# Layer-3 aggregation moved to split float32r matmuls, with attention buffers moved into the early-freed SBUF region

A Trainium2 kernel in raw Bass, reviewed for correctness before it was run.

## The reference

~~~python
import numpy as np
import jax
import jax.numpy as jnp
def _softmax(x, axis=-1):
    return jax.nn.softmax(x, axis=axis)
def _gelu(x):
    return jax.nn.gelu(x, approximate=True)
def _silu(x):
    return jax.nn.silu(x)
def _sigmoid(x):
    return jax.nn.sigmoid(x)
def _layernorm(x, axis=-1, eps=1e-05):
    m = jnp.mean(x, axis=axis, keepdims=True)
    v = jnp.var(x, axis=axis, keepdims=True)
    return (x - m) / jnp.sqrt(v + eps)
def _scatter_add(tgt, idx, src, axis=0):
    return tgt.at[idx].add(src)
def _segment_sum(src, seg, n):
    return jax.ops.segment_sum(src, seg, n)
kernel_name = 'mk_gnn_preln_d4_gnn_r32_900d8f'
def setup_inputs(seed: int=0):
    np.random.seed(seed)
    _w = jnp.asarray
    def _rec_inputs():
        import jax
        import jax.numpy as jnp
        _gk = jax.random.key(seed)
        x = -0.0002928 + 1 * jax.random.normal(jax.random.fold_in(_gk, 1), (256, 512), jnp.float32)
        _s = jax.random.randint(jax.random.fold_in(_gk, 2), (2048,), 0, 256, jnp.int32)
        _d = jax.random.randint(jax.random.fold_in(_gk, 3), (2048,), 0, 256, jnp.int32)
        _loop = jnp.arange(256, dtype=jnp.int32)
        src = jnp.concatenate([_s, _d, _loop])
        dst = jnp.concatenate([_d, _s, _loop])
        _o = jnp.argsort(dst, stable=True)
        src = src[_o]
        dst = dst[_o]
        edge_weight = jax.random.uniform(jax.random.fold_in(_gk, 13), (4352,), jnp.float32, 0.0, 0.999994)
        return (x, src, dst, edge_weight)
    x, src, dst, edge_weight = _rec_inputs()
    def _L0_gnn_setup():
        import jax, jax.numpy as jnp
        import numpy as np
        N = 256
        D = 512
        E = 8192
        STEPS = 3
        key = jax.random.key(seed)
        k1, k2, k3 = jax.random.split(key, 3)
        x = jax.random.normal(k1, (N, D), dtype=jnp.float32)
        edge_index = jax.random.randint(k2, (2, E), 0, N, dtype=jnp.int32)
        W = jax.random.normal(k3, (D, D), dtype=jnp.float32) / np.sqrt(D)
        b = jnp.zeros((D,), dtype=jnp.float32)
        diffusion_weights = jnp.ones((STEPS + 1,), dtype=jnp.float32) / (STEPS + 1)
        return {'x': x, 'edge_index': edge_index, 'W': W, 'b': b, 'diffusion_weights': diffusion_weights}
    _L0_gnn_all = _L0_gnn_setup()
    _L0_gnn_in = {k: v for k, v in _L0_gnn_all.items() if k in ('W', 'b', 'diffusion_weights')}
    del _L0_gnn_all
    def _L1_gnn_setup():
        import jax, jax.numpy as jnp
        import numpy as np
        N, E, H, D_IN, D_PRIME = (50000, 25000, 8, 512, 64)
        def _segment_softmax(scores, seg, num_segments):
            smax = jax.ops.segment_max(scores, seg, num_segments=num_segments)
            ex = jnp.exp(scores - smax[seg])
            denom = jax.ops.segment_sum(ex, seg, num_segments=num_segments)
            return ex / denom[seg]
        key = jax.random.key(seed)
        ks = jax.random.split(key, 6)
        x = jax.random.normal(ks[0], (N, D_IN), dtype=jnp.float32)
        edge_index = jax.random.randint(ks[1], (2, E), 0, N)
        Ws = jax.random.normal(ks[2], (H, D_IN, D_PRIME), dtype=jnp.float32) * 0.05
        Wb = jax.random.normal(ks[3], (H, D_PRIME), dtype=jnp.float32) * 0.05
        a_w = jax.random.normal(ks[4], (H, 2 * D_PRIME), dtype=jnp.float32) * 0.05
        a_b = jax.random.normal(ks[5], (H,), dtype=jnp.float32) * 0.05
        return dict(x=x, edge_index=edge_index, Ws=Ws, Wb=Wb, a_w=a_w, a_b=a_b)
    _L1_gnn_all = _L1_gnn_setup()
    _L1_gnn_in = {k: v for k, v in _L1_gnn_all.items() if k in ('Ws', 'Wb', 'a_w', 'a_b')}
    del _L1_gnn_all
    def _L2_gnn_setup():
        import jax, jax.numpy as jnp
        import numpy as np
        N_NODES = 50000
        N_EDGES = 25000
        D_IN = 512
        D_OUT = 512
        EPS = 1e-05
        key = jax.random.key(seed)
        k1, k2, k3, k4, k5 = jax.random.split(key, 5)
        x = jax.random.normal(k1, (N_NODES, D_IN), dtype=jnp.float32)
        edge_index = jax.random.randint(k2, (2, N_EDGES), 0, N_NODES, dtype=jnp.int64)
        s = 1.0 / np.sqrt(D_IN)
        W_l = jax.random.uniform(k3, (D_OUT, D_IN), jnp.float32, -s, s)
        b_l = jnp.zeros((D_OUT,), jnp.float32)
        W_r = jax.random.uniform(k4, (D_OUT, D_IN), jnp.float32, -s, s)
        gamma = jnp.ones((D_OUT,), jnp.float32)
        beta = jnp.zeros((D_OUT,), jnp.float32)
        return {'x': x, 'edge_index': edge_index, 'W_l': W_l, 'b_l': b_l, 'W_r': W_r, 'gamma': gamma, 'beta': beta}
    _L2_gnn_all = _L2_gnn_setup()
    _L2_gnn_in = {k: v for k, v in _L2_gnn_all.items() if k in ('W_l', 'b_l', 'W_r', 'gamma', 'beta')}
    del _L2_gnn_all
    def _L3_gnn_setup():
        import jax, jax.numpy as jnp
        import numpy as np
        N_NODES = 625
        N_EDGES = 5000
        N_IN = 512
        N_OUT = 512
        key = jax.random.key(seed)
        k1, k2, k3, k4, k5 = jax.random.split(key, 5)
        x = jax.random.normal(k1, (N_NODES, N_IN), dtype=jnp.float32)
        vals = jax.random.uniform(k2, (N_EDGES,), dtype=jnp.float32)
        bound = 1.0 / np.sqrt(N_IN)
        weight = jax.random.uniform(k3, (N_OUT, N_IN), minval=-bound, maxval=bound, dtype=jnp.float32)
        row = jax.random.randint(k4, (N_EDGES,), 0, N_NODES, dtype=jnp.int32)
        col = jax.random.randint(k5, (N_EDGES,), 0, N_NODES, dtype=jnp.int32)
        return {'x': x, 'vals': vals, 'weight': weight, 'row': row, 'col': col}
    _L3_gnn_all = _L3_gnn_setup()
    _L3_gnn_in = {k: v for k, v in _L3_gnn_all.items() if k in ('weight',)}
    del _L3_gnn_all
    return {'x': x, 'src': src, 'dst': dst, 'edge_weight': edge_weight, 'L0_gnn_W': _L0_gnn_in['W'], 'L0_gnn_b': _L0_gnn_in['b'], 'L0_gnn_diffusion_weights': _L0_gnn_in['diffusion_weights'], 'L1_gnn_Ws': _L1_gnn_in['Ws'], 'L1_gnn_Wb': _L1_gnn_in['Wb'], 'L1_gnn_a_w': _L1_gnn_in['a_w'], 'L1_gnn_a_b': _L1_gnn_in['a_b'], 'L2_gnn_W_l': _L2_gnn_in['W_l'], 'L2_gnn_b_l': _L2_gnn_in['b_l'], 'L2_gnn_W_r': _L2_gnn_in['W_r'], 'L2_gnn_gamma': _L2_gnn_in['gamma'], 'L2_gnn_beta': _L2_gnn_in['beta'], 'L3_gnn_weight': _L3_gnn_in['weight']}
def reference(x, src, dst, edge_weight, L0_gnn_W, L0_gnn_b, L0_gnn_diffusion_weights, L1_gnn_Ws, L1_gnn_Wb, L1_gnn_a_w, L1_gnn_a_b, L2_gnn_W_l, L2_gnn_b_l, L2_gnn_W_r, L2_gnn_gamma, L2_gnn_beta, L3_gnn_weight):
    import jax
    import jax.numpy as jnp
    def _L0_gnn_ref(x, edge_index, W, b, diffusion_weights):
        import jax, jax.numpy as jnp
        import numpy as np
        N = 256
        D = 512
        E = 8192
        STEPS = 3
        h = x @ W + b
        row, col = (edge_index[0], edge_index[1])
        adj = jnp.zeros((N, N), dtype=h.dtype)
        adj = adj.at[row, col].set(1.0)
        adj = adj.at[col, row].set(1.0)
        adj = adj + jnp.eye(N, dtype=h.dtype)
        row_sum = adj.sum(axis=1, keepdims=True)
        adj = adj / jnp.maximum(row_sum, 1.0)
        out = diffusion_weights[0] * h
        cur = h
        for i in range(STEPS):
            cur = adj @ cur
            out = out + diffusion_weights[i + 1] * cur
        return jax.nn.relu(out)
    def _L1_gnn_ref(x, edge_index, Ws, Wb, a_w, a_b):
        import jax, jax.numpy as jnp
        import numpy as np
        N, E, H, D_IN, D_PRIME = (50000, 25000, 8, 512, 64)
        def _segment_softmax(scores, seg, num_segments):
            smax = jax.ops.segment_max(scores, seg, num_segments=num_segments)
            ex = jnp.exp(scores - smax[seg])
            denom = jax.ops.segment_sum(ex, seg, num_segments=num_segments)
            return ex / denom[seg]
        v_src, v_tgt = (edge_index[0], edge_index[1])
        n = x.shape[0]
        outs = []
        for h in range(Ws.shape[0]):
            Wx = x @ Ws[h] + Wb[h]
            d = Wx.shape[-1]
            s = Wx[v_tgt] @ a_w[h, :d] + Wx[v_src] @ a_w[h, d:] + a_b[h]
            s = jax.nn.leaky_relu(s, negative_slope=0.2)
            alpha = _segment_softmax(s, v_tgt, n)
            outs.append(jax.ops.segment_sum(alpha[:, None] * Wx[v_src], v_tgt, num_segments=n))
        return jnp.stack(outs, axis=1).reshape(n, -1)
    def _L2_gnn_ref(x, edge_index, W_l, b_l, W_r, gamma, beta):
        import jax, jax.numpy as jnp
        import numpy as np
        N_NODES = 50000
        N_EDGES = 25000
        D_IN = 512
        D_OUT = 512
        EPS = 1e-05
        N = x.shape[0]
        src = edge_index[0]
        dst = edge_index[1]
        agg = jax.ops.segment_sum(x[src], dst, num_segments=N)
        deg = jax.ops.segment_sum(jnp.ones_like(dst, jnp.float32), dst, num_segments=N)
        mean_nb = agg / jnp.maximum(deg, 1.0)[:, None]
        h = mean_nb @ W_l.T + b_l + x @ W_r.T
        h = jax.nn.relu(h)
        mu = jnp.mean(h, axis=0)
        var = jnp.mean((h - mu) ** 2, axis=0)
        out = (h - mu) * jax.lax.rsqrt(var + EPS) * gamma + beta
        return out
    def _L3_gnn_ref(x, vals, weight, row, col):
        import jax, jax.numpy as jnp
        import numpy as np
        N_NODES = 625
        N_EDGES = 5000
        N_IN = 512
        N_OUT = 512
        n = x.shape[0]
        msgs = x[col] * vals[:, None]
        agg = jax.ops.segment_sum(msgs, row, num_segments=n)
        return jnp.einsum('nd,od->no', agg, weight)
    edge_index = jnp.stack([src, dst])
    h = jnp.maximum(_layernorm(x, axis=-1), 0.0)
    x = x + _L0_gnn_ref(h, edge_index, L0_gnn_W, L0_gnn_b, L0_gnn_diffusion_weights)
    h = jnp.maximum(_layernorm(x, axis=-1), 0.0)
    x = x + _L1_gnn_ref(h, edge_index, L1_gnn_Ws, L1_gnn_Wb, L1_gnn_a_w, L1_gnn_a_b)
    h = jnp.maximum(_layernorm(x, axis=-1), 0.0)
    x = x + _L2_gnn_ref(h, edge_index, L2_gnn_W_l, L2_gnn_b_l, L2_gnn_W_r, L2_gnn_gamma, L2_gnn_beta)
    h = jnp.maximum(_layernorm(x, axis=-1), 0.0)
    x = x + _L3_gnn_ref(h, edge_weight, L3_gnn_weight, src, dst)
    return x
_drawn_inputs = setup_inputs
def setup_inputs(seed=0):
    import zlib
    import numpy as np
    out = dict(_drawn_inputs(seed))
    spreads = {'L0_gnn_b': (0.0, 0.1),
     'L0_gnn_diffusion_weights': (0.25, 0.6),
     'L2_gnn_b_l': (0.0, 0.1),
     'L2_gnn_gamma': (1.0, 0.2),
     'L2_gnn_beta': (0.0, 0.1)}
    factors = {'L1_gnn_a_b': 8.0}
    for name, (base, spread) in spreads.items():
        noise = np.random.default_rng([zlib.crc32(name.encode()), seed]).standard_normal(out[name].shape)
        drawn = base * np.exp(spread * noise) if base else spread * noise
        out[name] = jnp.asarray(drawn.astype(out[name].dtype))
    for name, factor in factors.items():
        out[name] = (out[name] * factor).astype(out[name].dtype)
    return out
~~~

## The kernel before

This version passed the check below.

Parts that the change does not touch are left out, as marked.

~~~python
from contextlib import ExitStack
import concourse.bass as bass
from concourse import mybir
ALU = mybir.AluOpType
ACT = mybir.ActivationFunctionType
F32 = mybir.dt.float32
BF16 = mybir.dt.bfloat16
F32R = mybir.dt.float32r
I32 = mybir.dt.int32
P = 128
EPS = 1e-5
SLOPE = 0.2
STEEP = 4.0
NO_EDGE = -1e30
FLOOR = -1e29
TINY = 1e-30
def gnn_program(nc: bass.Bass, x, edges, edge_w, w0, ws, wl_T, wr_T, w3_T, rows, cols, out):
    N, D = x.shape
    E = edge_w.shape[0] * edge_w.shape[1]
    H, DP = 8, 64
    NT = N // P
    KT = D // P
    ET = E // P
    PAIRS = ET // 2
    CHUNKS = [(0, 1), (1, 5), (5, 9), (9, 12), (12, PAIRS)]
    HALF = H // 2
    ZB = 4
    PIECES = [(0, 0, D, 6), (1, 0, D // 2, 7), (1, D // 2, D, 0)]
    CGB = 0
    with ExitStack() as ctx:
        def sb(name, shape, dt=F32, stack=ctx):
            return stack.enter_context(nc.sbuf_tensor(name, shape, dt))
        sems = {}
        def sem(name):
            sems[name] = ctx.enter_context(nc.semaphore(name))
            return sems[name]
        with ExitStack() as early:
            w0_s = sb("w_l0", [P, KT, D], stack=early)
            prod_s = sb("prod", [P, KT, D], stack=early)
            hwb = sb("hwb", [P, NT, D], stack=early)
            wx = sb("wx", [P, NT, H, DP], stack=early)
        wl_low, wl_high = (sb(f"wl_{part}", [P, KT, D], F32R) for part in ("low", "high"))
        wl_part = [wl_high, wl_low]
        agg2T_part = [sb(f"agg2T_{part}", [P, KT, N], F32R) for part in ("high", "low")]
        edges_i = sb("edges_i", [P, 2, ET], I32)
        edges_bf = sb("edges_bf", [P, 2, ET], BF16)
        ew = sb("ew", [P, ET])
        ew_rest = sb("ew_rest", [P, ET])
        ew_part = sb("ew_part", [P, 2, ET], BF16)
        ew_lo32 = sb("ew_lo32", [P, ET])
        node_id = sb("node_id", [P, N, 2], BF16)
        src_hot = sb("src_hot", [P, PAIRS, N, 2], BF16)
        dst_hot = sb("dst_hot", [P, PAIRS, N, 2], BF16)
        src_w = [src_hot] + [sb(f"src_w{i}", [P, PAIRS, N, 2], BF16) for i in (1, 2)]
        xs = [sb(f"x{i}", [P, NT, D]) for i in range(2)]
        xs = [xs[i % 2] for i in range(5)]
        hs = [sb(f"h{i}", [P, NT, D]) for i in range(2)]
        hs = [hs[i % 2] for i in range(4)]
        ws_s, wl_s, w3_s = (sb(f"w_{n}", [P, KT, D]) for n in ("l1", "l2l", "l3"))
        wr_s = ws_s
        w_part = [sb(f"w_{part}", [P, KT, D], F32R) for part in ("high", "low")]
        xT_part = [sb(f"xT_{part}", [P, KT, N], F32R) for part in ("high", "low")]
        THREE = ((0, 0), (0, 1), (1, 0))
        rows_s = sb("rows_s", [P, rows.shape[1]])
        cols_s = sb("cols_s", [P, cols.shape[1]])
        b0_b = rows_s[:, 0:D]
        wb_b = rows_s[:, D:2 * D]
        dw_b = rows_s[:, 2 * D:2 * D + 4]
        ab_b = rows_s[:, 2 * D + 4:2 * D + 4 + H]
        beta_b = rows_s[:, 2 * D + 4 + H:3 * D + 4 + H]
        a_b = rows_s[:, 3 * D + 4 + H:5 * D + 4 + H].rearrange("p (j n) -> p j n", j=2)
        ident = sb("ident", [P, P])
        eye = sb("eye", [P, NT, N])
        probs = sb("probs", [P, H, NT, N])
        eye_w = {i: probs[:, i - 1] for i in (1, 2)}
        eps_s = sb("eps_s", [P, 1])
        warm = sb("warm", [P, 1])
        prod = [prod_s[:, :, :], probs[:, 4:8].rearrange("p h t n -> p h (t n)")]
        mask = sb("mask", [P, NT, N])
        prod_b = [hs[1][:, 0, :], mask[:].rearrange("p t n -> p (t n)")]
        v_s = sb("v_s", [P, KT + 1, 2, H])
        v_part = [sb(f"v_{part}", [P, KT + 1, 2 * H], F32R) for part in ("high", "low")]
        zeros = sb("zeros", [P, D], BF16)
        wb_part = [sb(f"wb_{part}", [1, D], F32R) for part in ("high", "low")]
        ones_r = sb("ones_r", [1, N], F32R)
        ident_r = sb("ident_r", [16, 16], F32R)
        cnt = sb("cnt", [P, NT, N])
        cnt_T = sb("cnt_T", [P, NT, N])
        sym = probs[:, 2]
        poly = [probs[:, 3], wx[:].rearrange("p t h d -> p (t h d)")[:, 0:NT * N].rearrange("p (t n) -> p t n", t=NT), probs[:, 3]]
        cnt_mean = eye
        weighted_T = cnt_T
        rsum = sb("rsum", [P, NT])
        dinv = sb("dinv", [P, NT])
        dinv_w3 = sb("dinv_w3", [P, NT])
        rsum_w0 = sb("rsum_w0", [P, NT])
        deg = sb("deg", [P, NT])
        deg1 = sb("deg1", [P, NT])
        rdeg = sb("rdeg", [P, NT])
        sum0 = sb("sum0", [P, NT])
        nmean0 = sb("nmean0", [P, NT])
        sq0 = sb("sq0", [P, NT])
        sum_a = sb("sum_a", [P, 4, 2])
        nmean_a = sb("nmean_a", [P, 4, 2])
        sq_a = sb("sq_a", [P, 4])
        bst = sb("bst", [P, 4, NT, 6])
        bmv = sb("bmv", [P, 4, NT, 2])
        sd = sb("sd", [P, 4, NT])
        rs = sb("rs", [P, 4, NT])
        nmr = sb("nmr", [P, 4, NT])
        tu = sb("tu", [P, NT, 2, H])
        tuT = [sb(f"tuT_{part}", [16, N], F32R) for part in ("high", "low")]
        zmax = sb("zmax", [P, NT, H])
        top = sb("top", [P, NT, H])
        smax = sb("smax", [P, NT, H])
        shift = sb("shift", [P, NT, H])
        t4 = sb("t4", [P, NT, H])
        nt = sb("nt", [P, H])
        z_s, term = ([buf[:, i].rearrange("p (t n) -> p t n", t=NT) for i in range(ZB)] for buf in (prod[0], w0_s))
        den = sb("den", [P, NT, H])
        rden = sb("rden", [P, NT, H])
        r_s = probs[:, 0:2].rearrange("p h t n -> p (h t) n")
        y_s = probs[:, 2:4].rearrange("p h t n -> p (h t) n")
        bn6 = sb("bn6", [P, KT, 6])
        bn2 = sb("bn2", [P, KT, 2])
        bn_sd = sb("bn_sd", [P, KT])
        bn_rs = sb("bn_rs", [P, KT])
        bn_sc = sb("bn_sc", [P, KT])
        bank = [ctx.enter_context(nc.psum_tensor(f"bank{i}", [P, 512], F32)) for i in range(8)]
        def halves(b):
            return bank[b][:, :].rearrange("p (a n) -> p a n", a=2)
        UB = (4, 5, 1, 0)
        TU = 0
        MIX = 4
        ATT = ((4, 5), (0, 1))
        BY_DVE = (5,)
        TB = (3, 6, 7)
        for name in ("ld_edges", "ld_ew", "ld_x0", "ld_x1", "ld_w0", "ld_ws", "ld_wl", "ld_wr", "ld_w3", "ld_rows",
                     "ld_cols", "node_ids", "ident_ok", "eye_ok", "eye_w_ok", "x2_beta", "identr_ok", "prod_ok",
                     "halved_ok", "zero_ok", "ew_ok", "hot_ok", "srcw0_ok", "counted", "srcw1_ok", "srcw2_ok",
                     "counts_pe", "cnt_act", "cntT_pe", "cntT_ok", "sym_ok", "dinv_ok", "rsum_ok", "y2s_ok", "poly0_ok",
                     "prod1_pe", "poly1_ok", "prod2_pe", "poly2_ok", "mask_ok", "rdeg_ok", "rdegb_pe", "cntmean_ok",
                     "h0T_pe", "h0T_hi", "h0T_lo", "hw_pe", "hwb_ok", "mix_pe", "mixrelu_ok", "sum0_ok", "nmean0_ok",
                     "sq0_ok", "v_ok", "vb_ok", "h1T_pe", "h1T_hi", "h1T_lo", "ws_hi", "ws_lo", "wr_hi", "wr_lo",
                     "w3_hi", "w3_lo", "l2r_pe", "v_hi", "v_lo", "tu_pe", "tu_ok", "tuT_pe", "tuT_ok", "tuT_lo",
                     "ones_ok", "wb_hi", "wb_lo", "w0_hi", "w0_lo", "zeros_ok", "ub_pe", "zmax_ok", "top_ok", "smax_ok",
                     "shift_ok", "wx_pe", "wx_ok", "relu4_ok", "steep_dve", "nt_ok", "shift1_ok", "t4_ok", "leaky_ok",
                     "exp_ok", "term_ok", "termT_pe", "probs_act", "probs_dve", "att_pe", "scaled_ok", "x2_ok", "h2T_pe",
                     "h2T_hi", "h2T_lo", "agg2_pe", "agg2_hi", "agg2_lo", "wl_hi", "wl_lo", "l2_pe", "relu_ok", "bn_ok",
                     "bnsd_ok", "y_ok", "yT_pe", "weighed_pe", "wT_ok", "agg3_pe", "agg3_hi", "agg3_lo", "l3_pe", "x_ok",
                     "warm_ok", "stored", "dve_own", "pool_own"):
            sem(name)
        for layer in range(4):
            for name in ("sd", "nmr", "h_act", "h_dve") + (("mv",) if layer else ()) + (("sum", "nmean", "sq") if layer else ()):
                sem(f"ln{layer}_{name}")
        S = sems
        block = ctx.enter_context(nc.Block())
        @block.sync
        def _(sp):
            sp.dma_start(edges_i[:], edges).then_inc(S["ld_edges"], 16)
            sp.dma_start(ew[:], edge_w).then_inc(S["ld_ew"], 16)
            sp.dma_start(xs[0][:, 0, :], x[0:P, :]).then_inc(S["ld_x0"], 16)
            sp.dma_start(xs[0][:, 1, :], x[P:N, :]).then_inc(S["ld_x1"], 16)
            sp.dma_start(w0_s[:], w0.rearrange("(k p) n -> p k n", p=P)).then_inc(S["ld_w0"], 16)
            sp.dma_start(rows_s[:], rows.broadcast_to([P, rows.shape[1]])).then_inc(S["ld_rows"], 16)
            sp.dma_start(cols_s[:], cols).then_inc(S["ld_cols"], 16)
            for dst, src, name in ((ws_s, ws, "ld_ws"), (wl_s, wl_T, "ld_wl"), (w3_s, w3_T, "ld_w3"), (wr_s, wr_T, "ld_wr")):
                if name == "ld_wr":
                    sp.wait_ge(S["ws_lo"], 1)
                sp.dma_start(dst[:], src.rearrange("(k p) n -> p k n", p=P)).then_inc(S[name], 16)
            for i, (t, a, b, _) in enumerate(PIECES):
                sp.wait_ge(S["x_ok"], i + 1)
                sp.dma_start(out[t * P:(t + 1) * P, a:b], xs[4][:, t, a:b]).then_inc(S["stored"], 16)
            sp.wait_ge(S["stored"], 16 * len(PIECES))
        @block.gpsimd
        def _(pool):
            nc.gpsimd.memset(eps_s[:], EPS).then_inc(S["zero_ok"], 1)
            nc.gpsimd.iota(node_id[:], pattern=[[1, N], [0, 2]], base=0, channel_multiplier=0,
                           allow_small_or_imprecise_dtypes=True).then_inc(S["node_ids"], 1)
            nc.gpsimd.memset(ident[:], 0.0).then_inc(S["pool_own"], 1)
            nc.gpsimd.memset(eye[:], 0.0).then_inc(S["pool_own"], 1)
# ... lines 182 to 184 left out
            pool.wait_ge(S["ew_ok"], 1)
            nc.gpsimd.tensor_tensor(ew_rest[:], ew[:], ew_part[:, 0, :], ALU.subtract).then_inc(S["pool_own"], 1)
            pool.wait_ge(S["pool_own"], 3)
            nc.gpsimd.tensor_copy(ew_part[:, 1, :], ew_rest[:]).then_inc(S["ew_ok"], 1)
            pool.wait_ge(S["ew_ok"], 2)
            nc.gpsimd.tensor_tensor(ew_lo32[:], ew_rest[:], ew_part[:, 1, :], ALU.subtract).then_inc(S["ew_ok"], 1)
            pool.wait_ge(S["ew_ok"], 3)
            nc.gpsimd.affine_select(out=ident[:], in_=ident[:], compare_op=ALU.not_equal, fill=1.0, base=0,
# ... lines 193 to 221 left out
            def low_weights(raw, high_ok, low_ok, steps=1):
                pool.wait_ge(S[high_ok], steps)
                nc.gpsimd.tensor_tensor(w_part[1][:], raw[:], w_part[0][:].bitcast(F32), ALU.subtract).then_inc(S[low_ok], 1)
                pool.wait_ge(S[low_ok], 1)
            pool.wait_ge(S["wb_hi"], 1)
            nc.gpsimd.tensor_tensor(wb_part[1][:], wb_b[0:1], wb_part[0][:].bitcast(F32), ALU.subtract).then_inc(S["wb_lo"], 1)
            pool.wait_ge(S["wb_lo"], 1)
            low_weights(ws_s, "ws_hi", "ws_lo")
# ... lines 230 to 238 left out
            pool.wait_ge(S["wl_hi"], KT)
            nc.gpsimd.tensor_tensor(wl_part[1][:], wl_s[:], wl_part[0][:].bitcast(F32), ALU.subtract).then_inc(S["wl_lo"], 1)
            pool.wait_ge(S["wl_lo"], 1)
            for t, name in enumerate(("ln2_h_act", "ln2_h_dve")):
# ... lines 243 to 248 left out
        def _(act):
# ... lines 250 to 279 left out
            for t in range(NT):
                act.wait_ge(S[f"ld_x{t}"], 16)
                nc.scalar.activation(hs[0][:, t, :], xs[0][:, t, :], ACT.Identity, accum_out=sum0[:, t:t + 1]).then_inc(S["sum0_ok"], 1)
            act.wait_ge(S["sum0_ok"], NT)
            nc.scalar.mul(nmean0[:], sum0[:], -1.0 / D).then_inc(S["nmean0_ok"], 1)
# ... lines 285 to 295 left out
            act.wait_ge(S["ld_w0"], 16)
            nc.scalar.copy(w_part[0][:], w0_s[:]).then_inc(S["w0_hi"], 1)
            for j in range(2):
                act.wait_ge(S["h0T_pe"], j + 1)
                nc.scalar.copy(xT_part[0][:, 2 * j:2 * j + 2, :], halves(4 + j)).then_inc(S["h0T_hi"], 1)
            for t in range(NT):
                act.wait_ge(S["counts_pe"], t + 1)
                nc.scalar.copy(cnt[:, t, :], bank[t][:, 0:N]).then_inc(S["cnt_act"], 1)
            act.wait_ge(S["ld_rows"], 16)
            act.wait_ge(S["eye_ok"], 1)
# ... lines 306 to 309 left out
            act.wait_ge(S["ld_rows"], 16)
            nc.scalar.copy(wb_part[0][:], wb_b[0:1]).then_inc(S["wb_hi"], 1)
            act.wait_ge(S["ld_ws"], 16)
            act.wait_ge(S["hw_pe"], NT)
            nc.scalar.copy(w_part[0][:], ws_s[:]).then_inc(S["ws_hi"], 1)
            act.wait_ge(S["dinv_ok"], 1)
            for t in range(NT):
# ... lines 317 to 320 left out
            for j in range(2):
                act.wait_ge(S["h1T_pe"], j + 1)
                nc.scalar.activation(xT_part[0][:, 2 * j:2 * j + 2, :], halves(4 + j), ACT.Relu).then_inc(S["h1T_hi"], 1)
            nc.scalar.activation(warm[:], eps_s[:], ACT.Exp).then_inc(S["warm_ok"], 1)
            act.wait_ge(S["tuT_pe"], 1)
            nc.scalar.copy(tuT[0][:], bank[3][0:2 * H, 0:N]).then_inc(S["tuT_ok"], 1)
            def steep_side(h):
                act.wait_ge(S["zmax_ok"], NT * h + 1)
# ... lines 329 to 340 left out
            def sources_first(h):
                act.wait_ge(S["termT_pe"], h + 1)
                nc.scalar.copy(probs[:, h], halves(TB[h % len(TB)])).then_inc(S["probs_act"], 1)
            def split_wl(a, b):
                act.wait_ge(S["leaky_ok"], H)
                act.wait_ge(S["ld_wl"], 16)
                for k in range(a, b):
                    nc.scalar.copy(wl_part[0][:, k], wl_s[:, k]).then_inc(S["wl_hi"], 1)
            def split_wr(a, b):
                act.wait_ge(S["ld_wr"], 16)
                act.wait_ge(S["wx_pe"], NT)
                for k in range(a, b):
                    nc.scalar.copy(w_part[0][:, k], wr_s[:, k]).then_inc(S["wr_hi"], 1)
            act.wait_ge(S["t4_ok"], 1)
            steep_side(0)
            steep_side(1)
            def project_1_out(t):
                act.wait_ge(S["wx_pe"], t + 1)
                nc.scalar.copy(wx[:, t].rearrange("p h d -> p (h d)"), bank[6 + t][:]).then_inc(S["wx_ok"], 1)
            for h in range(H):
                if h + 2 < H:
# ... lines 362 to 365 left out
                if h == H - 1:
                    split_wr(0, 2)
                if h and h - 1 not in BY_DVE:
                    sources_first(h - 1)
            split_wr(2, 3)
# ... lines 371 to 374 left out
            layernorm_act(2)
            split_wl(0, 1)
            for j in range(2):
                act.wait_ge(S["h2T_pe"], j + 1)
                nc.scalar.copy(xT_part[0][:, 2 * j:2 * j + 2, :], halves(4 + j)).then_inc(S["h2T_hi"], 1)
            for j in range(2):
                split_wl(2 * j + 1, min(2 * j + 3, KT))
                act.wait_ge(S["agg2_pe"], j + 1)
                nc.scalar.copy(agg2T_part[0][:, 2 * j:2 * j + 2, :], halves(j)).then_inc(S["agg2_hi"], 1)
            weight_low(4)
            for m in range(KT):
                act.wait_ge(S["l2_pe"], m + 1)
                nc.scalar.activation(r_s[:, m, :], bank[4 + m][:, 0:N], ACT.Relu,
                                     bias=cols_s[:, CGB + m:CGB + m + 1]).then_inc(S["relu_ok"], 1)
                act.wait_ge(S["bn_ok"], m + 1)
                nc.scalar.activation(bn_sd[:, m:m + 1], bn2[:, m, 1:2], ACT.Sqrt, bias=eps_s[:, 0:1]).then_inc(S["bnsd_ok"], 1)
            act.wait_ge(S["ld_w3"], 16)
            act.wait_ge(S["l2r_pe"], 1)
            nc.scalar.copy(w_part[0][:], w3_s[:]).then_inc(S["w3_hi"], 1)
            first_deviation(3)
            layernorm_act(3)
            act.wait_ge(S["weighed_pe"], 1)
            nc.scalar.copy(weighted_T[:], halves(2)).then_inc(S["wT_ok"], 1)
            for j in range(2):
                act.wait_ge(S["agg3_pe"], j + 1)
                nc.scalar.copy(xT_part[0][:, 2 * j:2 * j + 2, :], halves(4 + j)).then_inc(S["agg3_hi"], 1)
        @block.vector
        def _(dve):
            own = [0]
            def then(ins):
                own[0] += 1
                ins.then_inc(S["dve_own"], 1)
                dve.wait_ge(S["dve_own"], own[0])
            def layernorm_dve(layer, relu=True):
                then(nc.vector.bn_stats(bst[:, layer, 1, :], xs[layer][:, 1, :]))
                nc.vector.bn_aggr(bmv[:, layer, 1, :], bst[:, layer, 1, :]).then_inc(S[f"ln{layer}_mv"], 1)
                dve.wait_ge(S[f"ln{layer}_sd"], 1)
                then(nc.vector.reciprocal(rs[:, layer, 0:1], sd[:, layer, 0:1]))
                last = (None, 0, 1, 0)[layer]
                nc.vector.tensor_tensor(nmr[:, layer, 0:1], nmean_a[:, layer, last:last + 1], rs[:, layer, 0:1], ALU.mult
                                        ).then_inc(S[f"ln{layer}_nmr"], 1)
                dve.wait_ge(S[f"ln{layer}_sd"], 2)
                then(nc.vector.reciprocal(rs[:, layer, 1:2], sd[:, layer, 1:2]))
                shifted = nc.vector.tensor_scalar(hs[layer][:, 1, :], xs[layer][:, 1, :], bmv[:, layer, 1, 0:1], rs[:, layer, 1:2],
                                                  ALU.subtract, ALU.mult)
                if not relu:
                    shifted.then_inc(S[f"ln{layer}_h_dve"], 1)
                    return
                then(shifted)
                nc.vector.tensor_scalar(hs[layer][:, 1, :], hs[layer][:, 1, :], 0.0, None, ALU.max).then_inc(S[f"ln{layer}_h_dve"], 1)
            def one_hot(hot, which, c):
                a, b = CHUNKS[c]
# ... lines 427 to 451 left out
            dve.wait_ge(S["w0_hi"], 1)
            nc.vector.tensor_tensor(w_part[1][:], w0_s[:], w_part[0][:].bitcast(F32), ALU.subtract).then_inc(S["w0_lo"], 1)
            dve.wait_ge(S["ew_ok"], 1)
            weight_high(0)
            for j in range(2):
                dve.wait_ge(S["h0T_hi"], j + 1)
                nc.vector.tensor_tensor(xT_part[1][:, 2 * j:2 * j + 2, :], halves(4 + j), xT_part[0][:, 2 * j:2 * j + 2, :].bitcast(F32),
                                        ALU.subtract).then_inc(S["h0T_lo"], 1)
            def score_vectors(j):
                if j:
# ... lines 462 to 473 left out
            for t in range(NT):
                nc.vector.tensor_tensor(sym[:, t, :], cnt[:, t, :], halves(3)[:, t, :], ALU.add).then_inc(S["cntT_ok"], 1)
            for t in range(NT):
                dve.wait_ge(S["cntT_ok"], t + 1)
# ... lines 478 to 480 left out
            dve.wait_ge(S["ld_rows"], 16)
            nc.vector.tensor_scalar(rsum[:], rsum[:], 1.0, None, ALU.max).then_inc(S["rsum_ok"], 1)
            dve.wait_ge(S["rsum_ok"], 1)
            nc.vector.reciprocal(dinv[:], rsum[:]).then_inc(S["dinv_ok"], 1)
# ... lines 485 to 487 left out
            for t in range(NT):
                nc.vector.scalar_tensor_tensor(out=poly[0][:, t, :], in0=sym[:, t, :], scalar=dinv_w3[:, t:t + 1], in1=eye_w[2][:, t, :],
                                               op0=ALU.mult, op1=ALU.add).then_inc(S["poly0_ok"], 1)
            nc.vector.tensor_scalar(rsum_w0[:], rsum[:], dw_b[:, 0:1], None, ALU.mult).then_inc(S["y2s_ok"], 1)
            for t in range(NT):
                nc.vector.tensor_scalar(cnt_T[:, t, :], halves(3)[:, t, :], 1.0, 0.0, ALU.mult, ALU.add,
# ... lines 494 to 513 left out
            dve.wait_ge(S["zeros_ok"], 1)
            nc.vector.tensor_scalar(ones_r[:], zeros[0:1, 0:N], 1.0, None, ALU.add).then_inc(S["ones_ok"], 1)
            dve.wait_ge(S["hw_pe"], 2)
            nc.vector.tensor_tensor(hwb[:, 1, :], bank[7][:], b0_b, ALU.add).then_inc(S["hwb_ok"], 1)
# ... lines 518 to 531 left out
            dve.wait_ge(S["v_hi"], 1)
            nc.vector.tensor_tensor(v_part[1][:], v_f, v_part[0][:].bitcast(F32), ALU.subtract).then_inc(S["v_lo"], 1)
            for j in range(2):
                dve.wait_ge(S["h1T_hi"], j + 1)
                nc.vector.scalar_tensor_tensor(out=xT_part[1][:, 2 * j:2 * j + 2, :], in0=halves(4 + j), scalar=0.0,
                                               in1=xT_part[0][:, 2 * j:2 * j + 2, :].bitcast(F32), op0=ALU.max, op1=ALU.subtract).then_inc(S["h1T_lo"], 1)
            weight_high(2)
            dve.wait_ge(S["cntT_ok"], 2 * NT)
            nc.vector.tensor_scalar(mask[:], cnt_T[:], 0.0, NO_EDGE, ALU.is_equal, ALU.mult).then_inc(S["mask_ok"], 1)
            dve.wait_ge(S["tuT_ok"], 1)
            nc.vector.tensor_tensor(tuT[1][:], bank[3][0:2 * H, 0:N], tuT[0][:].bitcast(F32), ALU.subtract).then_inc(S["tuT_lo"], 1)
            dve.wait_ge(S["rdegb_pe"], 1)
            dve.wait_ge(S["eye_w_ok"], 2)
# ... lines 545 to 547 left out
            def masked_source(h, dt):
# ... lines 549 to 552 left out
                nc.vector.tensor_tensor_reduce(
                    out=z_s[h % ZB][:, dt, :], in0=halves(UB[h // 2])[:, h % 2, :], in1=mask[:, dt, :], scale=1.0, scalar=FLOOR,
                    op0=ALU.add, op1=ALU.max, accum_out=zmax[:, dt, h:h + 1]).then_inc(S["zmax_ok"], 1)
            def steep_side(h):
                if h >= ZB:
# ... lines 558 to 561 left out
            def shifts(g):
# ... lines 563 to 567 left out
                nc.vector.scalar_tensor_tensor(out=smax[:, :, hh], in0=top[:, :, hh], scalar=SLOPE, in1=top[:, :, hh],
                                               op0=ALU.mult, op1=ALU.max).then_inc(S["smax_ok"], 1)
                dve.wait_ge(S["smax_ok"], g + 1)
                nc.vector.tensor_tensor(shift[:, 1, hh], t_v[:, 1], smax[:, 1, hh], ALU.subtract).then_inc(S["shift1_ok"], 1)
                nc.vector.scalar_tensor_tensor(out=shift[:, 0, hh], in0=t_v[:, 0], scalar=SLOPE, in1=smax[:, 0, hh],
                                               op0=ALU.mult, op1=ALU.subtract).then_inc(S["shift_ok"], 1)
            def times_counts(h, dt):
                if dt == 0:
# ... lines 576 to 600 left out
            for h in range(2):
                for dt in range(NT):
                    masked_source(h, dt)
                if h == 0:
# ... lines 605 to 607 left out
                    dve.wait_ge(S["tu_ok"], 1)
                    nc.vector.tensor_scalar(t4[:], tu[:, :, 0, :], STEEP, None, ALU.mult).then_inc(S["t4_ok"], 1)
                    nc.vector.tensor_scalar(nt[:], tu[:, 1, 0, :], -1.0, None, ALU.mult).then_inc(S["nt_ok"], 1)
                    dve.wait_ge(S["nt_ok"], 1)
                steep_side(h)
# ... lines 613 to 618 left out
            def sources_first(h):
                dve.wait_ge(S["termT_pe"], h + 1)
                nc.vector.tensor_copy(probs[:, h], halves(TB[h % len(TB)])).then_inc(S["probs_dve"], 1)
            for h in range(H):
                if HALF <= h + 2 < H:
# ... lines 624 to 637 left out
            dve.wait_ge(S["x2_ok"], 2)
            layernorm_dve(2)
            for j in range(2):
                dve.wait_ge(S["h2T_hi"], j + 1)
                nc.vector.tensor_tensor(xT_part[1][:, 2 * j:2 * j + 2, :], halves(4 + j), xT_part[0][:, 2 * j:2 * j + 2, :].bitcast(F32),
                                        ALU.subtract).then_inc(S["h2T_lo"], 1)
            for j in range(2):
                dve.wait_ge(S["agg2_hi"], j + 1)
                nc.vector.tensor_tensor(agg2T_part[1][:, 2 * j:2 * j + 2, :], halves(j), agg2T_part[0][:, 2 * j:2 * j + 2, :].bitcast(F32),
                                        ALU.subtract).then_inc(S["agg2_lo"], 1)
            weight_high(4)
            def norm_features(m):
                dve.wait_ge(S["bnsd_ok"], m + 1)
                one = slice(m, m + 1)
                then(nc.vector.reciprocal(bn_rs[:, one], bn_sd[:, one]))
                then(nc.vector.tensor_tensor(bn_sc[:, one], bn_rs[:, one], cols_s[:, CGB + KT + m:CGB + KT + m + 1], ALU.mult))
                nc.vector.tensor_scalar(y_s[:, m, :], r_s[:, m, :], bn2[:, m, 0:1], bn_sc[:, one], ALU.subtract, ALU.mult
                                        ).then_inc(S["y_ok"], 1)
            for m in range(KT):
                dve.wait_ge(S["relu_ok"], m + 1)
                then(nc.vector.bn_stats(bn6[:, m, :], r_s[:, m, :]))
                nc.vector.bn_aggr(bn2[:, m, :], bn6[:, m, :]).then_inc(S["bn_ok"], 1)
                if m:
                    norm_features(m - 1)
            norm_features(KT - 1)
            dve.wait_ge(S["x2_beta"], NT)
            dve.wait_ge(S["yT_pe"], 1)
            nc.vector.scalar_tensor_tensor(out=xs[3][:, 0, :], in0=bank[0][:], scalar=1.0, in1=xs[2][:, 0, :], op0=ALU.mult, op1=ALU.add,
                                           accum_out=sum_a[:, 3, 0:1]).then_inc(S["ln3_sum"], 1)
            dve.wait_ge(S["yT_pe"], NT)
            then(nc.vector.tensor_tensor(xs[3][:, 1, :], bank[1][:], xs[2][:, 1, :], ALU.add))
            layernorm_dve(3)
            for j in range(2):
                dve.wait_ge(S["agg3_hi"], j + 1)
                nc.vector.tensor_tensor(xT_part[1][:, 2 * j:2 * j + 2, :], halves(4 + j), xT_part[0][:, 2 * j:2 * j + 2, :].bitcast(F32),
                                        ALU.subtract).then_inc(S["agg3_lo"], 1)
            for i, (t, a, b, out_bank) in enumerate(PIECES):
                dve.wait_ge(S["l3_pe"], i + 1)
                nc.vector.tensor_tensor(xs[4][:, t, a:b], bank[out_bank][:, a:b], xs[3][:, t, a:b], ALU.add).then_inc(S["x_ok"], 1)
        @block.tensor
        def _(pe):
            def project_1(t, a, b):
                for k in range(a, b):
                    for i, (x_part, part) in enumerate(THREE):
                        last = nc.tensor.matmul(bank[6 + t][:], xT_part[x_part][:, k, t * P:(t + 1) * P], w_part[part][:, k, :],
                                                start=(k + i == 0), stop=False)
                if b == KT:
                    for part in range(2):
                        last = nc.tensor.matmul(bank[6 + t][:], ones_r[:, 0:P], wb_part[part][:], start=False, stop=(part == 1))
                    last.then_inc(S["wx_pe"], 1)
            def keep_warm(b, n):
                pe.wait_ge(S["zeros_ok"], 1)
                for _ in range(n):
                    nc.tensor.matmul(bank[b][:], zeros[:, 0:P], zeros[:], start=True, stop=True)
            def count_edges(c):
                pe.wait_ge(S["hot_ok"], 2 * c + 2)
                for g in range(*CHUNKS[c]):
                    for i in range(2):
                        for half in range(NT):
                            last = nc.tensor.matmul(bank[half][:, 0:N], src_hot[:, g, half * P:(half + 1) * P, i],
                                                    dst_hot[:, g, :, i], start=(g + i == 0), stop=(g == PAIRS - 1 and i == 1))
                            if g == PAIRS - 1 and i == 1:
                                last.then_inc(S["counts_pe"], 1)
                            elif g == CHUNKS[c][1] - 1 and i == 1 and half == NT - 1:
                                last.then_inc(S["counted"], 1)
            def weigh_edges(a, b):
# ... lines 704 to 713 left out
                if b == ET:
                    last.then_inc(S["weighed_pe"], 1)
            def transpose_h(layer, name):
                for t in range(NT):
# ... lines 718 to 734 left out
            def sym_times(mat, out_halves):
# ... lines 736 to 738 left out
                return last
            def aggregate_T(layer, mat, banks, name):
                for k in range(KT):
                    for t in range(NT):
# ... lines 743 to 766 left out
            pe.wait_ge(S["poly0_ok"], NT)
            sym_times(poly[0], halves(4)).then_inc(S["prod1_pe"], 1)
            pe.wait_ge(S["rdeg_ok"], 1)
            row_of(bank[1], lambda t: rdeg[:, t:t + 1]).then_inc(S["rdegb_pe"], 1)
            project_0(1, 0, 2)
            pe.wait_ge(S["poly1_ok"], NT)
            sym_times(poly[1], halves(5)).then_inc(S["prod2_pe"], 1)
            project_0(1, 2, KT)
            pe.wait_ge(S["poly2_ok"], NT)
# ... lines 776 to 858 left out
            transpose_h(2, "h2T_pe")
            aggregate_T(2, cnt_mean, (0, 1), "agg2_pe")
            pe.wait_ge(S["h2T_hi"], 2)
            pe.wait_ge(S["h2T_lo"], 2)
            pe.wait_ge(S["wr_hi"], KT)
            pe.wait_ge(S["wr_lo"], 1)
            for m in range(KT):
                for k in range(KT):
                    for i, (x_part, part) in enumerate(THREE):
                        last = nc.tensor.matmul(bank[4 + m][:, 0:N], w_part[part][:, k, m * P:(m + 1) * P], xT_part[x_part][:, k, :],
                                                start=(k + i == 0), stop=False)
            last.then_inc(S["l2r_pe"], 1)
            pe.wait_ge(S["agg2_lo"], 2)
            pe.wait_ge(S["wl_lo"], 1)
            for m in range(KT):
                for k in range(KT):
                    for i, (x_part, part) in enumerate(THREE):
                        last = nc.tensor.matmul(bank[4 + m][:, 0:N], wl_part[part][:, k, m * P:(m + 1) * P], agg2T_part[x_part][:, k, :],
                                                start=False, stop=(k == KT - 1 and i == 2))
                last.then_inc(S["l2_pe"], 1)
            weigh_edges(22, 26)
            for m in range(KT):
                pe.wait_ge(S["y_ok"], m + 1)
                for t in range(NT):
                    last = nc.tensor.transpose(bank[t][:, m * P:(m + 1) * P], y_s[:, m, t * P:(t + 1) * P], ident[:])
                    if m == KT - 1:
                        last.then_inc(S["yT_pe"], 1)
            weigh_edges(26, ET)
            keep_warm(3, 1)
            pe.wait_ge(S["wT_ok"], 1)
            pe.wait_ge(S["ln3_h_act"], 1)
            pe.wait_ge(S["ln3_h_dve"], 1)
            aggregate_T(3, weighted_T, (4, 5), "agg3_pe")
            pe.wait_ge(S["w3_hi"], 1)
            pe.wait_ge(S["w3_lo"], 1)
            def project_3(piece, k_half):
                t, a, b, out_bank = PIECES[piece]
                for k in range(2 * k_half, 2 * k_half + 2):
                    for i, (x_part, part) in enumerate(THREE):
                        last = nc.tensor.matmul(bank[out_bank][:, a:b], xT_part[x_part][:, k, t * P:(t + 1) * P], w_part[part][:, k, a:b],
                                                start=(k + i == 0), stop=(k == KT - 1 and i == 2))
                if k_half == 1:
                    last.then_inc(S["l3_pe"], 1)
            for k_half in range(2):
                pe.wait_ge(S["agg3_hi"], k_half + 1)
                pe.wait_ge(S["agg3_lo"], k_half + 1)
                project_3(0, k_half)
                if k_half == 0:
                    project_3(1, 0)
            project_3(1, 1)
            project_3(2, 0)
            project_3(2, 1)
def kernel(x, src, dst, edge_weight, L0_gnn_W, L0_gnn_b, L0_gnn_diffusion_weights, L1_gnn_Ws, L1_gnn_Wb, L1_gnn_a_w,
           L1_gnn_a_b, L2_gnn_W_l, L2_gnn_b_l, L2_gnn_W_r, L2_gnn_gamma, L2_gnn_beta, L3_gnn_weight):
# ... lines 913 to 922 left out
    rows = np.concatenate([a(L0_gnn_b), a(L1_gnn_Wb).reshape(-1), a(L0_gnn_diffusion_weights), a(L1_gnn_a_b),
                           a(L2_gnn_beta), a(L1_gnn_a_w).reshape(heads, 2, dp).transpose(1, 0, 2).reshape(-1)])[None, :]
    arrays = {
        "x": a(x),
# ... lines 927 to 935 left out
    ins = [nc.dram_tensor(k, v.shape, mybir.dt.from_np(v.dtype), kind="ExternalInput").ap() for k, v in arrays.items()]
    out = nc.dram_tensor("out", x.shape, F32, kind="ExternalOutput").ap()
# ... lines 938 to 941 left out
~~~

## The change

The last layer's neighbour aggregation was a plain fp32 matmul of `hs[3]` with `weighted_T`. The change splits both operands into high and low float32r parts and sums three products, as the projections already do. To pay for the new buffers, `probs`, `mask` and `cnt` go into the `early` stack, so that `r_s`, `y_s`, `h3_part` and `wT_part` take over their bytes. The relu of the second node tile is folded into the split, and the low part of the adjacency is needed only by the third product.

~~~diff
--- before.py
+++ after.py
@@ -38,11 +38,17 @@
             w0_s = sb("w_l0", [P, KT, D], stack=early)
             prod_s = sb("prod", [P, KT, D], stack=early)
             hwb = sb("hwb", [P, NT, D], stack=early)
             wx = sb("wx", [P, NT, H, DP], stack=early)
+            probs = sb("probs", [P, H, NT, N], stack=early)
+            mask = sb("mask", [P, NT, N], stack=early)
+            cnt = sb("cnt", [P, NT, N], stack=early)
         wl_low, wl_high = (sb(f"wl_{part}", [P, KT, D], F32R) for part in ("low", "high"))
         wl_part = [wl_high, wl_low]
         agg2T_part = [sb(f"agg2T_{part}", [P, KT, N], F32R) for part in ("high", "low")]
+        r_s, y_s = (sb(f"l2_{name}", [P, KT, N]) for name in ("relu", "normed"))
+        h3_part = [sb(f"h3_{part}", [P, NT, D], F32R) for part in ("high", "low")]
+        wT_part = [sb(f"weighted_T_{part}", [P, NT, N], F32R) for part in ("high", "low")]
         edges_i = sb("edges_i", [P, 2, ET], I32)
         edges_bf = sb("edges_bf", [P, 2, ET], BF16)
         ew = sb("ew", [P, ET])
         ew_rest = sb("ew_rest", [P, ET])
@@ -70,27 +76,23 @@
         beta_b = rows_s[:, 2 * D + 4 + H:3 * D + 4 + H]
         a_b = rows_s[:, 3 * D + 4 + H:5 * D + 4 + H].rearrange("p (j n) -> p j n", j=2)
         ident = sb("ident", [P, P])
         eye = sb("eye", [P, NT, N])
-        probs = sb("probs", [P, H, NT, N])
         eye_w = {i: probs[:, i - 1] for i in (1, 2)}
         eps_s = sb("eps_s", [P, 1])
         warm = sb("warm", [P, 1])
         prod = [prod_s[:, :, :], probs[:, 4:8].rearrange("p h t n -> p h (t n)")]
-        mask = sb("mask", [P, NT, N])
         prod_b = [hs[1][:, 0, :], mask[:].rearrange("p t n -> p (t n)")]
         v_s = sb("v_s", [P, KT + 1, 2, H])
         v_part = [sb(f"v_{part}", [P, KT + 1, 2 * H], F32R) for part in ("high", "low")]
         zeros = sb("zeros", [P, D], BF16)
         wb_part = [sb(f"wb_{part}", [1, D], F32R) for part in ("high", "low")]
         ones_r = sb("ones_r", [1, N], F32R)
         ident_r = sb("ident_r", [16, 16], F32R)
-        cnt = sb("cnt", [P, NT, N])
         cnt_T = sb("cnt_T", [P, NT, N])
         sym = probs[:, 2]
         poly = [probs[:, 3], wx[:].rearrange("p t h d -> p (t h d)")[:, 0:NT * N].rearrange("p (t n) -> p t n", t=NT), probs[:, 3]]
         cnt_mean = eye
-        weighted_T = cnt_T
         rsum = sb("rsum", [P, NT])
         dinv = sb("dinv", [P, NT])
         dinv_w3 = sb("dinv_w3", [P, NT])
         rsum_w0 = sb("rsum_w0", [P, NT])
@@ -118,10 +120,8 @@
         nt = sb("nt", [P, H])
         z_s, term = ([buf[:, i].rearrange("p (t n) -> p t n", t=NT) for i in range(ZB)] for buf in (prod[0], w0_s))
         den = sb("den", [P, NT, H])
         rden = sb("rden", [P, NT, H])
-        r_s = probs[:, 0:2].rearrange("p h t n -> p (h t) n")
-        y_s = probs[:, 2:4].rearrange("p h t n -> p (h t) n")
         bn6 = sb("bn6", [P, KT, 6])
         bn2 = sb("bn2", [P, KT, 2])
         bn_sd = sb("bn_sd", [P, KT])
         bn_rs = sb("bn_rs", [P, KT])
@@ -146,9 +146,9 @@
                      "ones_ok", "wb_hi", "wb_lo", "w0_hi", "w0_lo", "zeros_ok", "ub_pe", "zmax_ok", "top_ok", "smax_ok",
                      "shift_ok", "wx_pe", "wx_ok", "relu4_ok", "steep_dve", "nt_ok", "shift1_ok", "t4_ok", "leaky_ok",
                      "exp_ok", "term_ok", "termT_pe", "probs_act", "probs_dve", "att_pe", "scaled_ok", "x2_ok", "h2T_pe",
                      "h2T_hi", "h2T_lo", "agg2_pe", "agg2_hi", "agg2_lo", "wl_hi", "wl_lo", "l2_pe", "relu_ok", "bn_ok",
-                     "bnsd_ok", "y_ok", "yT_pe", "weighed_pe", "wT_ok", "agg3_pe", "agg3_hi", "agg3_lo", "l3_pe", "x_ok",
+                     "bnsd_ok", "y_ok", "yT_pe", "weighed_pe", "wT_hi", "wT_lo", "h3_hi0", "h3_hi1", "h3_lo", "agg3_pe", "agg3_hi", "agg3_lo", "l3_pe", "x_ok",
                      "warm_ok", "stored", "dve_own", "pool_own"):
             sem(name)
         for layer in range(4):
             for name in ("sd", "nmr", "h_act", "h_dve") + (("mv",) if layer else ()) + (("sum", "nmean", "sq") if layer else ()):
@@ -392,10 +392,12 @@
             act.wait_ge(S["l2r_pe"], 1)
             nc.scalar.copy(w_part[0][:], w3_s[:]).then_inc(S["w3_hi"], 1)
             first_deviation(3)
             layernorm_act(3)
+            act.wait_ge(S["ln3_h_act"], 1)
+            nc.scalar.copy(h3_part[0][:, 0, :], hs[3][:, 0, :]).then_inc(S["h3_hi0"], 1)
             act.wait_ge(S["weighed_pe"], 1)
-            nc.scalar.copy(weighted_T[:], halves(2)).then_inc(S["wT_ok"], 1)
+            nc.scalar.copy(wT_part[0][:], halves(2)).then_inc(S["wT_hi"], 1)
             for j in range(2):
                 act.wait_ge(S["agg3_pe"], j + 1)
                 nc.scalar.copy(xT_part[0][:, 2 * j:2 * j + 2, :], halves(4 + j)).then_inc(S["agg3_hi"], 1)
         @block.vector
@@ -665,9 +667,17 @@
             nc.vector.scalar_tensor_tensor(out=xs[3][:, 0, :], in0=bank[0][:], scalar=1.0, in1=xs[2][:, 0, :], op0=ALU.mult, op1=ALU.add,
                                            accum_out=sum_a[:, 3, 0:1]).then_inc(S["ln3_sum"], 1)
             dve.wait_ge(S["yT_pe"], NT)
             then(nc.vector.tensor_tensor(xs[3][:, 1, :], bank[1][:], xs[2][:, 1, :], ALU.add))
-            layernorm_dve(3)
+            layernorm_dve(3, relu=False)
+            dve.wait_ge(S["ln3_h_dve"], 1)
+            nc.vector.tensor_scalar(h3_part[0][:, 1, :], hs[3][:, 1, :], 0.0, None, ALU.max).then_inc(S["h3_hi1"], 1)
+            for t in (1, 0):
+                dve.wait_ge(S[f"h3_hi{t}"], 1)
+                nc.vector.scalar_tensor_tensor(out=h3_part[1][:, t, :], in0=hs[3][:, t, :], scalar=0.0, in1=h3_part[0][:, t, :].bitcast(F32),
+                                               op0=ALU.max, op1=ALU.subtract).then_inc(S["h3_lo"], 1)
+            dve.wait_ge(S["wT_hi"], 1)
+            nc.vector.tensor_tensor(wT_part[1][:], halves(2), wT_part[0][:].bitcast(F32), ALU.subtract).then_inc(S["wT_lo"], 1)
             for j in range(2):
                 dve.wait_ge(S["agg3_hi"], j + 1)
                 nc.vector.tensor_tensor(xT_part[1][:, 2 * j:2 * j + 2, :], halves(4 + j), xT_part[0][:, 2 * j:2 * j + 2, :].bitcast(F32),
                                         ALU.subtract).then_inc(S["agg3_lo"], 1)
@@ -884,12 +894,19 @@
                     if m == KT - 1:
                         last.then_inc(S["yT_pe"], 1)
             weigh_edges(26, ET)
             keep_warm(3, 1)
-            pe.wait_ge(S["wT_ok"], 1)
-            pe.wait_ge(S["ln3_h_act"], 1)
-            pe.wait_ge(S["ln3_h_dve"], 1)
-            aggregate_T(3, weighted_T, (4, 5), "agg3_pe")
+            pe.wait_ge(S["h3_lo"], NT)
+            pe.wait_ge(S["wT_hi"], 1)
+            for j in range(2):
+                for i, (h_part, part) in enumerate(((0, 0), (1, 0), (0, 1))):
+                    if part:
+                        pe.wait_ge(S["wT_lo"], 1)
+                    for k in (2 * j, 2 * j + 1):
+                        for t in range(NT):
+                            last = nc.tensor.matmul(halves(4 + j)[:, k % 2, :], h3_part[h_part][:, t, k * P:(k + 1) * P], wT_part[part][:, t, :],
+                                                    start=(i + k % 2 + t == 0), stop=(i == 2 and t == NT - 1), skip_group_check=True)
+                last.then_inc(S["agg3_pe"], 1)
             pe.wait_ge(S["w3_hi"], 1)
             pe.wait_ge(S["w3_lo"], 1)
             def project_3(piece, k_half):
                 t, a, b, out_bank = PIECES[piece]
~~~

## The check

The check is the build for the chip, then a run in the instruction-level simulator with its race detector on. The run must end, and the outputs must be finite and agree with the reference within bounds. The ways it can end:

A. it passes
B. a data race: two accesses to the same memory (SBUF, PSUM or DRAM) that nothing orders, a PSUM bank conflict among them
C. a semaphore race: a wait that different increments can meet, or an increment or clear that is not ordered with a wait and can change what the wait sees
D. deadlock or hang: instructions wait on each other for ever, whether the build finds the cycle, the simulator stops, or the run times out
E. NaN or inf turns up in an output or on the way
F. wrong values: finite, but they differ from the reference by more than the check allows
G. a read of memory that was never written or still holds another tile's data, or an access out of bounds
H. the build refuses the kernel: no space, an operand or instruction that the hardware rules do not allow, or a check of the builder such as low-precision accumulation
I. the chip stops the program with an error

## The review, before the run

**SBUF overlay, the first risk.** Bytes per partition in `early`: `w0_s` 8192, `prod_s` 8192, `hwb` 4096, `wx` 4096, `probs` 16384, `mask` 2048, `cnt` 2048, in all 45056. The tensors allocated next are `wl_low` and `wl_high` at 8192 each, two `agg2T` at 4096, `r_s` and `y_s` at 4096, two `h3_part` at 4096 and two `wT_part` at 2048, also 45056.
- The old `wl` and `agg2T` overlays are unchanged. `r_s` lies on `probs[:, 0:2]` and `y_s` on `probs[:, 2:4]`, exactly the old views. Total space does not grow.
- `h3_part` high lies on heads 4 and 5, low on heads 6 and 7. The last readers are PE's attention matmuls. ACT has since waited for `l2_pe` and DVE for `yT_pe`, both later in PE order.
- `wT_part[0]` lies on `mask`. Its visible last reader is `masked_source`, ordered to ACT through `zmax_ok` and later semaphores.
- `wT_part[1]` lies on `cnt`. Its visible readers are the count transposes and `sym`, both long finished. `cnt_mean` lives in `eye`, so layer 2 does not need `cnt` late.

**Split of h.** ACT copies tile 0 without a relu. The old code passed `hs[3]` straight to `aggregate_T`, so `layernorm_act(3)` must already apply it.
- Tile 1 uses `relu=False`. The high part takes `ALU.max` with 0 and the low part is `max(h, 0) - high`. For tile 0 the extra max changes nothing.
- DVE waits for its own `ln3_h_dve`, then for `h3_hi1` and `h3_hi0`, before the low parts.

**Counts.** `h3_lo` gets two increments and PE waits for `NT` = 2, which also covers both high parts transitively. `wT_hi` and `wT_lo` get one each. `agg3_pe` gets one per `j`, matching the ACT loop. About 156 semaphores are named.

**PSUM groups, the place that deserves least trust.** Two column halves share bank `4 + j`, with `start=(i + k % 2 + t == 0)`.
- With `i` outermost, only the bank's first matmul has `start`. For `k = 2j, t = 0` it clears the written-bits of the full 2 KiB bank on all four quadrants. The other half then finds clear bits, so its first matmul overwrites and later ones add. The Trainium skill's PSUM page lists this as a valid idiom for disjoint columns.
- Each half gets 3 × 2 = 6 products. A second `start` would have lost a partial sum, but there is none.
- `skip_group_check=True` is passed on all of these matmuls. `weigh_edges` accumulates two halves in bank 2 over several calls, so it must rely on similar semantics, though its lines are hidden.

**Bank reuse.** Banks 4 and 5 last held layer-2 sums. ACT's relu reads them before `relu_ok`, then DVE raises `y_ok`, then PE proceeds. ACT reads bank 2 first; DVE reads it only after `wT_hi`. `keep_warm(3, 1)` touches bank 3, and the output pieces use 6, 7 and 0.

**Deadlock.** DVE needs `h3_hi0`, which ACT gives after `layernorm_act(3)`. That needs the DVE statistics and `ln3_nmr`, issued before the new waits. ACT then needs `weighed_pe`, which PE raises before its new waits. PE blocks on `wT_lo` inside `j = 0`, and DVE reaches that without `agg3_pe`. There is no cycle.

**Shapes and dtypes.** The stationary operand is 128 `dst` nodes by 128 features and the moving one 128 `dst` nodes by 256 `src` nodes, giving the transposed aggregate of the old call. ACT and DVE writes to F32R and `.bitcast(F32)` reads follow working code. Each DVE instruction has at most one PSUM input, and SBUF inputs start at partition 0.

**Numerics.** Only low × low is dropped, as in `THREE`.

Chances: A 0.89, B 0.04, C 0.01, D 0.01, E 0.005, F 0.02, G 0.005, H 0.015, I 0.005.

Forecast: A

## The result

The version passed the check.

## Why

The version passed, so no access was reported as racing and the outputs agreed with the reference. No earlier try and no run with a part left out is shown. Every slip below is therefore derived from the code and not run.

**Shared bank in the new aggregation.** The halves for `k = 2j` and `k = 2j + 1` lie in bank `4 + j`, and both stay open across all three `i` passes. The line `start=(i + k % 2 + t == 0)` is true for one matmul per bank: `i = 0`, `k = 2j`, `t = 0`. It clears the written-bits of the whole bank. The odd half then finds its bits clear, overwrites with its first product and adds the rest. Each half receives 3 × 2 = 6 products. With `start=(i + t == 0)`, the odd half's start would come after the even half's two `i = 0` products. The even half's first `i = 1` matmul would then overwrite the high × high sum. That would be finite wrong values.

**Overlay.** The seven tensors in `early` total 45056 bytes per partition, and so do the ten allocated after them, from `wl_low` to the second `wT_part`. Taken in order without gaps, `r_s` and `y_s` land on heads 0–1 and 2–3 of `probs`, the places of the removed views. `h3_part` lands on heads 4–7, `wT_part[0]` on `mask` and `wT_part[1]` on `cnt`. The writes to `h3_part` and `wT_part` come late: ACT has passed `act.wait_ge(S["l2_pe"], m + 1)` and DVE `dve.wait_ge(S["yT_pe"], NT)`. A different order of allocation could put a new tensor on an old one still in use, which would be a race or a read of memory that holds another tensor's data.

**Split of h.** Tile 1 now leaves `layernorm_dve(3, relu=False)` without relu. Both its parts apply it: `0.0, None, ALU.max` for the high part, and `op0=ALU.max, op1=ALU.subtract` for the low. Had the high part been a plain copy, a negative `h` would leave high negative and low equal to minus high. The first two products would nearly cancel, but high × `wT_part[1]` would remain. Tile 0's high part is a plain copy. It relies on relu already done in `layernorm_act(3)`, which the old direct use of `hs[3]` required.

**Order between engines.** PE waits for `h3_lo` to reach `NT`. The two increments come after `h3_hi1` and `h3_hi0`, so all four pieces are ready. The wait on `wT_lo` precedes the first read of `wT_part[1]`; without it DVE's write would race with PE's read. Bank 2 has two readers, ACT's copy and DVE's subtract, kept apart by `dve.wait_ge(S["wT_hi"], 1)`.

**No cycle.** DVE computes `wT_part[1]` before the loop that waits for `agg3_hi`. Placed after that loop, it would hang: PE would wait for `wT_lo` inside `j = 0`, ACT for `agg3_pe` and DVE for `agg3_hi`.

**Not settled.** The size of the error margin is not printed, so how close three float32r products come to the bound is unknown. The last readers of `probs`, `mask` and `cnt` lie partly in lines left out. For them the clean race report stands in place of a reading.

## On a chip

The pass leaves open the speed and the exact float32r rounding on silicon; nothing shown measures either for this kernel. The shared-bank accumulation follows a form that the Trainium skill's PSUM page lists as working: one clearing matmul per bank and quadrants, then disjoint columns.

## The review in hindsight

The forecast was right. The deciding step was working out `start=(i + k % 2 + t == 0)` with `i` outermost: one clear per bank, the odd half overwriting on clear bits, six products per half. The byte-by-byte overlay count and the check that DVE "reaches that without `agg3_pe`" answered the other two serious risks as far as the printed lines go.

One real flaw: the review calls the count transposes "visible readers" of `cnt`. Only ACT's copy into `cnt` and the `sym` add are printed; the transposes can only be inferred, from the `cntT_pe` name and from `halves(3)` being written to `cnt_T`. The same paragraph's "both long finished" therefore rests on one printed reader. The clean race report agrees with the conclusion.

## What to carry to other kernels

When two interleaved accumulation groups use disjoint columns of one PSUM bank on the same partitions, list the matmuls in issue order and check that the first one there, and no later one, has `start`; the Trainium skill's PSUM page warns that a second one makes the other group overwrite its partial sum without an error. When a buffer moves into a region that is freed and reused, add up the bytes in allocation order and name what each new tensor covers. When a wait goes in the middle of a producing loop, check that the engine that makes the increment reaches it without needing output that the loop produces only after the wait.
